# A change to a kernel

A Trainium2 kernel in raw Bass. Each change is traced through the code before it is run; then its result is given, and at the end why.

## The inputs

The reference program's inputs, by name, type and shape:

~~~text
x: float32 [4, 256, 256]
itok_B_1_2: int32 [4]
itok_B_17_1546: int32 [4]
_lenS: int32 [4]
L0_cond_W_down: float32 [3, 256, 128]
L0_cond_b_down: float32 [3, 128]
L0_cond_W_up: float32 [3, 128, 256]
L0_cond_b_up: float32 [3, 256]
L0_cond_gamma: float32 [3, 256]
L0_cond_beta: float32 [3, 256]
L1_cond_Wq: float32 [256, 256]
L1_cond_Wk: float32 [256, 256]
L1_cond_Wv: float32 [256, 256]
L1_cond_Wp: float32 [256, 256]
L1_cond_bp: float32 [256]
L1_cond_cW1: float32 [256, 1024]
L1_cond_cb1: float32 [1024]
L1_cond_cW2: float32 [1024, 256]
L1_cond_cb2: float32 [256]
L1_cond_mW1: float32 [512, 1024]
L1_cond_mb1: float32 [1024]
L1_cond_mW2: float32 [1024, 256]
L1_cond_mb2: float32 [256]
L2_cond_W_down: float32 [3, 256, 128]
L2_cond_b_down: float32 [3, 128]
L2_cond_W_up: float32 [3, 128, 256]
L2_cond_b_up: float32 [3, 256]
L2_cond_ln_w: float32 [3, 256]
L2_cond_ln_b: float32 [3, 256]
L3_cond_W_down: float32 [3, 256, 128]
L3_cond_b_down: float32 [3, 128]
L3_cond_W_up: float32 [3, 128, 256]
L3_cond_b_up: float32 [3, 256]
L3_cond_gamma: float32 [3, 256]
L3_cond_beta: float32 [3, 256]
~~~

## The kernel

This version passes the check below. Parts that the changes do not touch are left out, as marked.

~~~python
from contextlib import ExitStack
import concourse.bass as bass
from concourse import mybir
P = 128
F32 = mybir.dt.float32
F32R = mybir.dt.float32r
I32 = mybir.dt.int32
ALU = mybir.AluOpType
ACT = mybir.ActivationFunctionType
AX_X = mybir.AxisListType.X
B, S, V = 4, 256, 256
KF = V // P
TT = S // P
CB = 2
NC = B // CB
CT = CB * S
HT = 4 * V // P
E = 3
LN_EPS = 1e-5
HI, LO = 0, 1
PASSES = ((HI, HI), (HI, LO), (LO, HI))
PIECE = 512
RAW_SLOTS = 6
ADP_SLOTS = 4
HID_SLOTS = 3
RING = 6
LAYERS = (0, 2, 3)
BD = {0: 0, 2: 5, 3: 10}
GAMMA = {0: 1, 2: 6}
BETA = {0: 3, 2: 8}
EV = 11
CB1, MB1, BP, CB2, MB2 = 0, HT, 2 * HT, 2 * HT + KF, 2 * HT + 2 * KF
SV = 2 * HT + 3 * KF
def splitter(piece):
    kind, i = piece
    if kind == "x" or (kind == "adp" and i[0] == 0) or (kind == "mn" and i < 2):
        return "AV"
    return "P"
def order():
    o = []
    def split(kind, i):
        o.append(("W", (kind, i)))
    for b in range(2):
        split("x", b)
        split("adp", (0, b))
        o.append(("D", (0, b)))
    split("mn", 2)
    split("mn", 3)
    chain = [("D",), ("U",), ("N",), ("MN",), ("T",), ("Y",), ("S", "E", "V"), ("PT",), ("A",)]
    weights = iter(range(20))
    done = {("D", 0), ("D", 1)}
    for step in range(B + len(chain)):
        for k in reversed(range(len(chain))):
            b = step - k
            if not 0 <= b < B:
                continue
            for kind in chain[k]:
                if (kind, b) in done:
                    continue
                if kind == "MN":
                    if b < 2:
                        o.append(("MN", b))
                    continue
                if kind == "D":
                    split("x", b)
                    split("adp", (0, b))
                    if b == 2:
                        split("mn", 0)
                        split("mn", 1)
                o.append((kind, (0, b) if kind in "DUNT" else b))
        if step >= 1:
            for i in range(2 if step < 9 else 1):
                n = next(weights, None)
                if n is not None:
                    split("w", n)
    late = [("W", ("w", n)) for n in weights]
    adapters = [("W", ("adp", (l, b))) for c in range(NC) for b in range(CB * c, CB * c + CB) for l in (2, 3)]
    def tail(bs):
        seq = [("D", 2), ("U", 2), ("N", 2), ("T", 2), ("D", 3), ("U", 3), ("F", 3)]
        out = []
        for step in range(len(seq) + len(bs) - 1):
            for k in reversed(range(len(seq))):
                if 0 <= step - k < len(bs):
                    out.append((seq[k][0], (seq[k][1], bs[step - k])))
        return out
    for c in range(NC):
        fill = late + adapters[:4] if c == 0 else []
        work = tail(range(0, CB)) if c == 1 else []
        mlp = []
        for ht in range(HT):
            mlp.append([("H1", (c, ht))] + ([("CMS", (c, ht - 1))] if ht else []))
        mlp.append([("CMS", (c, HT - 1)), ("CE", c)])
        mlp.append([("H2A", (c, 0)), ("H2A", (c, 1)), ("H2A", (c, 2)), ("H2B", (c, 0))])
        for ht in range(1, HT):
            nxt = [("H2A", (c, ht + 2))] if ht + 2 < HT else []
            mlp.append([("H2B", (c, ht)), ("MOD", (c, ht - 1))] + nxt)
        mlp.append([("MOD", (c, HT - 1))] + [("ME", b) for b in range(CB * c, CB * c + CB)])
        per = -(-len(work) // (len(mlp) - 3)) if work else 0
        for i, group in enumerate(mlp):
            o.extend(group)
            for _ in range(2):
                if fill:
                    o.append(fill.pop(0))
            if i >= 1 and work:
                o.extend(work[:per])
                del work[:per]
            if c == 1 and 9 <= i and adapters[4:]:
                o.append(adapters.pop(4))
        o.extend(fill + work)
        if c == 0:
            adapters = adapters
    o.extend(adapters[4:])
    o.extend(tail(range(CB, B)))
    assert len(set(o)) == len(o)
    return o
def build(nc, roles, codes, xs, weights, adapters, expert_vecs, expert_rows, vecs, out):
    ORDER = order()
    PIECES = [(*i, splitter(i)) for kind, i in ORDER if kind == "W"]
    nth_of, seen = {}, {}
    for kind, i in ORDER:
        seen[kind] = seen.get(kind, 0) + 1
        nth_of[(kind, i)] = seen[kind]
    def nth(kind, i):
        return nth_of[(kind, i)]
    bank_of, before = {}, {}
    last, n = [None] * RING, 0
    for kind, i in ORDER:
        if kind in ("D", "U", "T", "MN", "Y", "V", "S", "PT", "A", "H1", "H2A"):
            bank_of[(kind, i)] = n % RING
            before[(kind, i)] = last[n % RING]
            last[n % RING] = (kind, i)
            n += 1
    def hid(phase, c, ht):
        return (c * 2 + phase) * HT + ht
    slot_of, split_count, prev_in_slot = {}, {}, {}
    users = [None] * RAW_SLOTS
    counts = {"AV": 0, "P": 0}
    for n, (kind, i, who) in enumerate(PIECES):
        slot_of[(kind, i)] = n % RAW_SLOTS
        prev_in_slot[(kind, i)] = users[n % RAW_SLOTS]
        users[n % RAW_SLOTS] = (kind, i)
    who_of = {(k, i): w for k, i, w in PIECES}
    for kind, i in ORDER:
# ... lines 144 to 146 left out
    use_of_slot = {}
    for n, (kind, i, _) in enumerate(PIECES):
        use_of_slot[(kind, i)] = n // RAW_SLOTS + 1
# ... lines 150 to 152 left out
    with ExitStack() as ctx:
        def sb(name, shape, dt=F32):
            return ctx.enter_context(nc.sbuf_tensor(name, shape, dt))
        def sem(name):
            return ctx.enter_context(nc.semaphore(name))
        raw = sb("raw", [P, RAW_SLOTS, PIECE])
# ... lines 159 to 162 left out
        adp = sb("adp", [P, 2, ADP_SLOTS, PIECE], F32R)
        mn = sb("mn", [P, 2, 2, KF, V], F32R)
        xin = sb("xin", [P, 2, 2, KF, S], F32R)
        xmid = sb("xmid", [P, 2, 2, KF, S], F32R)
        res = sb("res", [P, B, KF, S])
        qk = sb("qk", [P, 2, KF, S], F32R)
        vv = sb("vv", [P, 2, 2, TT, V], F32R)
        prob = sb("prob", [P, TT, S])
# ... lines 171 to 173 left out
        hidden_full = sb("hidden_full", [P, 2, CT])
# ... lines 175 to 177 left out
        yn = sb("yn", [P, 2, TT, V])
        full = sb("full", [P, KF, S])
        gb = sb("gb", [P, 2, 2, V])
        rows = sb("rows", [P, 2, 3, V], F32R)
        ones_row = sb("ones_row", [P, B, P], F32R)
        ident_r = sb("ident_r", [P, P], F32R)
        ident = ident_r[:, :].bitcast(F32)
        ev = sb("ev", [P, B, EV])
        sv = sb("sv", [P, SV])
# ... lines 187 to 202 left out
        ring = [ctx.enter_context(nc.psum_tensor(f"ring{i}", [P, 512], F32)) for i in range(RING)]
        acc = ctx.enter_context(nc.psum_tensor("acc", [P, KF, CT], F32))
        def bank(kind, i, two=2):
            return ring[bank_of[(kind, i)]][:, :].rearrange("p (a b) -> p a b", a=two)
        s_raw = [sem(f"raw_landed{i}") for i in range(RAW_SLOTS)]
        s_vec, s_code, s_rows = sem("vecs_landed"), sem("codes_landed"), sem("rows_landed")
        s_ev = sem("expert_vecs_landed")
        s_gb = [sem(f"gamma_beta_landed{i}") for i in range(2)]
        s_out = sem("out_landed")
        act_w, dve_w, pool_hi, pool_w = sem("act_W_hi"), sem("dve_W_lo"), sem("pool_W_hi"), sem("pool_W_lo")
        pool_zero, pool_const = sem("pool_zeros"), sem("pool_constants")
        dve_const, dve_rows, dve_link = sem("dve_constants"), sem("dve_rows"), sem("dve_link")
        pe = {k: sem(f"pe_{k}") for k in ("D", "U", "T", "MN", "Y", "V", "S", "PT", "A", "hidden", "hidden_used")}
        act = {k: sem(f"act_{k}") for k in ("D", "N", "T", "MN", "Y", "V", "E", "PT", "A", "hidden", "CE")}
# ... lines 217 to 220 left out
        def freed(step):
# ... lines 222 to 238 left out
            return [(act["hidden"], 2 * (m + 1))]
        def split_done(piece):
            return (dve_w if who_of[piece] == "AV" else pool_w), split_count[piece]
        def split_target(piece, part):
            kind, i = piece
            if kind == "x":
                return xin[:, part, i % 2, :, :].rearrange("p a b -> p (a b)")
            if kind == "adp":
                return adp[:, part, adp_slot[i], :]
            if kind == "mn":
                return w4[:, part, 2 * i:2 * i + 2, :].rearrange("p a b -> p (a b)")
            if i < 4:
                return w1[:, part, 2 * i:2 * i + 2, :, :].rearrange("p a b c -> p (a b c)")
            if i < 8:
                return w2[:, part, 2 * (i - 4):2 * (i - 4) + 2, :].rearrange("p a b -> p (a b)")
            if i < 16:
                return w3[:, part, i - 8, :, :].rearrange("p a b -> p (a b)")
            return w4[:, part, 2 * (i - 16):2 * (i - 16) + 2, :].rearrange("p a b -> p (a b)")
        def target_free(piece):
            kind, i = piece
            if kind == "x" and i >= 2:
                return [(pe["U"], nth("U", (0, i - 2)))]
            if kind == "adp" and adp_before[i]:
                return [(pe["U"], nth("U", adp_before[i]))]
            if kind == "w" and i >= 16:
                return [(pe["MN"], 2)]
            return []
        def layer_in(l, b, part):
            return (xmid if l == 3 else xin)[:, part, b % 2]
        def attn_of(b, part, kf):
            return attn[:, b // CB, part, kf, (b % CB) * S:(b % CB + 1) * S]
        def pair(kind, i, part):
            return {"MN": mn[:, part, i % 2], "Y": qk[:, part], "V": vv[:, part, i % 2],
                    "PT": probT[:, part]}[kind]
        def layer_out(l, b):
            return res[:, b] if l == 0 else full
        li = {l: n for n, l in enumerate(LAYERS)}
        block = ctx.enter_context(nc.Block())
        @block.sync
        def _(sp):
            role = [sp.value_load(roles[0:1, b:b + 1], min_val=0, max_val=E - 1) for b in range(B)]
            def load(kind, i):
                slot = slot_of[(kind, i)]
                if prev_in_slot[(kind, i)]:
                    sp.wait_ge(*split_done(prev_in_slot[(kind, i)]))
                if kind == "adp":
                    src = adapters[bass.ds(role[i[1]] + E * li[i[0]], 1), :, :].rearrange("o p n -> p (o n)")
                else:
                    src = weights[{"mn": 0, "w": 4}[kind] + i, :, :]
                sp.dma_start(raw[:, slot, :], src).then_inc(s_raw[slot], 16)
            def gamma_beta(b):
                if b >= 2:
                    sp.wait_ge(dve["F"], 2 * nth("F", (3, b - 2)))
                sp.dma_start(gb[:, b % 2, :, :].rearrange("p a v -> p (a v)"),
                             expert_rows[bass.ds(role[b], 1), 3 * V:5 * V].partition_broadcast(P)
                             .rearrange("p o n -> p (o n)")).then_inc(s_gb[b % 2], 16)
            for n, (kind, i, _) in enumerate(PIECES):
                if kind != "x":
                    load(kind, i)
                if n == 1:
                    for b in range(B):
                        sp.dma_start(ev[:, b, :], expert_vecs[bass.ds(role[b], 1), :, :]
                                     .rearrange("o p n -> p (o n)")).then_inc(s_ev, 16)
                    for b in range(B):
                        sp.dma_start(full[b:b + 1, :, :].rearrange("p a b -> p (a b)"),
                                     expert_rows[bass.ds(role[b], 1), 0:2 * V]).then_inc(s_rows, 16)
                        sp.dma_start(yn[b:b + 1, 0, 0, :],
                                     expert_rows[bass.ds(role[b], 1), 2 * V:3 * V]).then_inc(s_rows, 16)
                if n == 20:
                    gamma_beta(0)
                    gamma_beta(1)
            for kind, i in ORDER:
                if kind != "F":
                    continue
                b = i[1]
                for tt in range(TT):
                    sp.wait_ge(dve["F"], TT * (nth("F", i) - 1) + tt + 1)
                    sp.dma_start(out[b, tt * P:(tt + 1) * P, :], res[:, b, tt, :]).then_inc(s_out, 16)
                if b < 2:
                    gamma_beta(b + 2)
            sp.wait_ge(s_out, 16 * B * TT)
        @block.gpsimd
        def _(pool):
            link = [0]
            def step(ins):
                link[0] += 1
                ins.then_inc(pool_eps, 1)
                pool.wait_ge(pool_eps, link[0])
            eye = yn[:, 1, 0, 0:P]
            pool.memset(eye, 0.0).then_inc(pool_zero, 1)
            pool.memset(prob[:, :, :], 1.0).then_inc(pool_zero, 1)
            pool.memset(mhalf[:, :], -0.5).then_inc(pool_const, 1)
            pool.iota(feat_i[:, :], pattern=[[P, KF]], base=0, channel_multiplier=1).then_inc(pool_const, 1)
            pool.wait_ge(pool_zero, 2)
            pool.affine_select(out=eye, in_=eye, compare_op=ALU.not_equal, fill=1.0, base=0,
                               pattern=[[-1, P]], channel_multiplier=1).then_inc(pool_const, 1)
            for b in range(B):
                pool.affine_select(out=prob[:, b // 2, (b % 2) * P:(b % 2 + 1) * P],
                                   in_=prob[:, b // 2, (b % 2) * P:(b % 2 + 1) * P],
                                   compare_op=ALU.is_equal, fill=0.0, base=-b,
                                   pattern=[[0, P]], channel_multiplier=1).then_inc(pool_const, 1)
            for kind, i in ORDER:
                if kind == "W" and who_of[i] == "P":
                    slot = slot_of[i]
                    pool.wait_ge(s_raw[slot], 16 * use_of_slot[i])
                    for s, v in target_free(i):
                        pool.wait_ge(s, v)
                    pool.tensor_scalar(split_target(i, HI), raw[:, slot, :], 1.0, 0.0, ALU.mult, ALU.add)\
                        .then_inc(pool_hi, 1)
                    pool.wait_ge(pool_hi, split_count[i])
                    pool.tensor_tensor(split_target(i, LO), raw[:, slot, :], split_target(i, HI).bitcast(F32),
                                       ALU.subtract).then_inc(pool_w, 1)
                if kind == "U":
                    n = li[i[0]]
                    pool.wait_ge(dve["U"], nth("U", i))
                    pool.tensor_tensor(rstd[:, n, i[1], :], veps[:, n, i[1], :], mhalf[:, :], ALU.pow)\
                        .then_inc(pool_rstd, 1)
        @block.scalar
        def _(a):
            for b in range(B):
                slot = slot_of[("x", b)]
                if prev_in_slot[("x", b)]:
                    continue
                a.dma_start(raw[:, slot, :], xs[b, :, :]).then_inc(s_raw[slot], 16)
            a.dma_start(code_i[:, :], codes.partition_broadcast(P).rearrange("p o n -> p (o n)")).then_inc(s_code, 16)
            a.dma_start(sv[:, :], vecs).then_inc(s_vec, 16)
            late_x = [b for b in range(B) if prev_in_slot[("x", b)]]
            def gelu_pair(hi, whole, src, bias, done):
                a.activation(hi, src, ACT.Gelu, bias=bias).then_inc(done, 1)
                a.activation(whole, src, ACT.Gelu, bias=bias).then_inc(done, 1)
            for kind, i in ORDER:
                if kind == "W" and who_of[i] == "AV":
                    slot = slot_of[i]
                    a.wait_ge(s_raw[slot], 16 * use_of_slot[i])
                    for s, v in target_free(i):
                        a.wait_ge(s, v)
                    a.activation(split_target(i, HI), raw[:, slot, :], ACT.Copy).then_inc(act_w, 1)
                    for b in late_x:
                        if prev_in_slot[("x", b)] == i:
                            a.wait_ge(*split_done(i))
                            s2 = slot_of[("x", b)]
                            a.dma_start(raw[:, s2, :], xs[b, :, :]).then_inc(s_raw[s2], 16)
                elif kind == "D":
                    l, b = i
                    k = nth("D", i)
                    if k == 1:
                        a.wait_ge(s_ev, 16 * B)
# ... lines 386 to 463 left out
        def _(v):
            link = [0]
            def step(ins):
                link[0] += 1
                ins.then_inc(dve_link, 1)
                v.wait_ge(dve_link, link[0])
            v.wait_ge(pool_const, 3 + B)
            v.tensor_copy(ident_r[:, :], yn[:, 1, 0, 0:P]).then_inc(dve_rows, 1)
            v.tensor_copy(ones_row[:, :, :].rearrange("p b n -> p (b n)"),
                          prob[:, :, :].rearrange("p a b -> p (a b)")).then_inc(dve_const, 1)
            def bias_rows():
                v.memset(rows[:, :, :, :].bitcast(F32), 0.0).then_inc(dve_link, 1)
                link[0] += 1
                v.wait_ge(dve_link, link[0])
                v.wait_ge(s_rows, 32 * B)
                v.tensor_copy(rows[0:B, HI, 0:2, :], full[0:B, :, :]).then_inc(dve_link, 1)
                v.tensor_copy(rows[0:B, HI, 2, :], yn[0:B, 0, 0, :]).then_inc(dve_link, 1)
                link[0] += 2
                v.wait_ge(dve_link, link[0])
                step(v.tensor_tensor(rows[0:B, LO, 0:2, :], full[0:B, :, :], rows[0:B, HI, 0:2, :].bitcast(F32),
                                     ALU.subtract))
                v.tensor_tensor(rows[0:B, LO, 2, :], yn[0:B, 0, 0, :], rows[0:B, HI, 2, :].bitcast(F32),
                                ALU.subtract).then_inc(dve_rows, 1)
            def cms_biases():
                v.wait_ge(s_code, 16)
                v.wait_ge(s_vec, 16)
                step(v.tensor_copy(code_f[:, :], code_i[:, :]))
                step(v.tensor_copy(feat_f[:, :], feat_i[:, :]))
                for kf in range(KF):
                    step(v.tensor_scalar(cbias[:, kf, :], code_f[:, :], feat_f[:, kf:kf + 1],
                                         sv[:, CB2 + kf:CB2 + kf + 1], ALU.is_equal, ALU.add))
                    ins = v.tensor_scalar(rbias[:, kf, :], cbias[:, kf, :], sv[:, MB2 + kf:MB2 + kf + 1], None, ALU.add)
                    if kf == 0:
                        step(ins)
                ins.then_inc(dve_const, 1)
            for kind, i in ORDER:
                if kind == "W" and who_of[i] == "AV":
                    v.wait_ge(act_w, split_count[i])
                    v.tensor_tensor(split_target(i, LO), raw[:, slot_of[i], :], split_target(i, HI).bitcast(F32),
                                    ALU.subtract).then_inc(dve_w, 1)
                elif kind == "D":
                    k = nth("D", i)
                    if k == 1:
                        bias_rows()
                    v.wait_ge(act["D"], 2 * k)
                    v.tensor_tensor(act_h[:, k % 2, LO, :], act_full[:, :], act_h[:, k % 2, HI, :].bitcast(F32),
                                    ALU.subtract).then_inc(dve["D"], 1)
                elif kind == "U":
                    l, b = i
# ... lines 513 to 542 left out
                    v.tensor_copy(xmid[:, HI, b % 2], layer_out(l, b)[:, :, :]).then_inc(dve["T"], 1)
# ... lines 544 to 546 left out
                elif kind in ("MN", "Y", "V", "PT"):
                    v.wait_ge(act[kind], nth(kind, i))
                    v.tensor_tensor(pair(kind, i, LO), bank(kind, i), pair(kind, i, HI).bitcast(F32),
                                    ALU.subtract).then_inc(dve[kind], 1)
                elif kind == "S":
                    v.wait_ge(pe["S"], nth("S", i))
                    step(v.tensor_reduce(smax[:, i, :], bank("S", i), AX_X, ALU.max))
                    v.tensor_scalar(nmax[:, i, :], smax[:, i, :], -V ** -0.5, None, ALU.mult).then_inc(dve["max"], 1)
                elif kind == "E":
                    v.wait_ge(act["E"], TT * nth("E", i))
# ... lines 557 to 560 left out
                    if i == B - 1:
                        cms_biases()
# ... lines 563 to 565 left out
                        v.scalar_tensor_tensor(out=attn_of(i, LO, kf), in0=bank("A", i)[:, kf, :],
                                               scalar=sv[:, BP + kf:BP + kf + 1], in1=attn_of(i, HI, kf).bitcast(F32),
                                               op0=ALU.add, op1=ALU.subtract).then_inc(dve["A"], 1)
# ... lines 569 to 605 left out
                    v.tensor_scalar(res[:, i], res[:, i], 0.0, 1.0, ALU.max, ALU.min).then_inc(dve["ME"], 1)
# ... lines 607 to 609 left out
                elif kind == "F":
# ... lines 611 to 614 left out
                    v.wait_ge(s_gb[b % 2], 16 * (b // 2 + 1))
                    for tt in range(TT):
                        step(v.scalar_tensor_tensor(out=res[:, b, tt, :], in0=bank("U", i)[:, tt, :],
                                                    scalar=mv[:, n, b, tt, 0:1], in1=gb[:, b % 2, 0, :],
                                                    op0=ALU.subtract, op1=ALU.mult))
# ... lines 620 to 623 left out
        def _(t):
            def take(step):
                if before[step]:
                    for s, n in freed(before[step]):
                        t.wait_ge(s, n)
            def products(out, pairs):
                todo = [(lhs(p), rhs(q)) for lhs, rhs in pairs for p, q in PASSES]
                for n, (l, r) in enumerate(todo):
                    ins = t.matmul(out, l, r, start=(n == 0), stop=(n == len(todo) - 1))
                return ins
            for kind, i in ORDER:
# ... lines 635 to 649 left out
                elif kind == "U":
# ... lines 651 to 655 left out
                    for tt in range(TT):
                        o = bank("U", i)[:, tt, :]
                        t.matmul(o, ones_row[:, b, :], rows[:, HI, li[l], :], start=True, stop=False)
                        t.matmul(o, ones_row[:, b, :], rows[:, LO, li[l], :], start=False, stop=False)
# ... lines 660 to 773 left out
def kernel(**inputs):
# ... lines 775 to 779 left out
    def tiles(w):
        return w.reshape(w.shape[0] // P, P, w.shape[1]).transpose(1, 0, 2)
    def columns(*vecs):
        return np.concatenate([u.reshape(-1, P).T for u in vecs], axis=1)
    def cut(w):
        return w.reshape(P, -1, PIECE).transpose(1, 0, 2)
    def hidden_tiles(w):
        k, h = w.shape
        return w.reshape(k // P, P, h // P, P).transpose(1, 2, 0, 3).reshape(P, -1)
    weights = np.concatenate([
        np.stack([tiles(a["L1_cond_" + n].T if n != "Wp" else a["L1_cond_Wp"]).reshape(P, PIECE)
                  for n in ("Wq", "Wk", "Wv", "Wp")]),
        cut(hidden_tiles(a["L1_cond_cW1"])), cut(tiles(a["L1_cond_cW2"]).reshape(P, -1)),
        cut(hidden_tiles(a["L1_cond_mW1"])), cut(tiles(a["L1_cond_mW2"]).reshape(P, -1))])
    adapters = np.stack([
        np.concatenate([tiles(a[f"L{l}_cond_W_down"][e]).reshape(P, -1), a[f"L{l}_cond_W_up"][e]], axis=1)
        for l in LAYERS for e in range(E)])
    expert_vecs = np.stack([columns(
        a["L0_cond_b_down"][e], a["L0_cond_gamma"][e], a["L0_cond_beta"][e],
        a["L2_cond_b_down"][e], a["L2_cond_ln_w"][e], a["L2_cond_ln_b"][e],
        a["L3_cond_b_down"][e]) for e in range(E)])
    expert_rows = np.concatenate([a["L0_cond_b_up"], a["L2_cond_b_up"], a["L3_cond_b_up"],
                                  a["L3_cond_gamma"], a["L3_cond_beta"]], axis=1)
    vecs = columns(*(a["L1_cond_" + n] for n in ("cb1", "mb1", "bp", "cb2", "mb2")))
    xs = a["x"].transpose(0, 2, 1).reshape(B, KF, P, S).transpose(0, 2, 1, 3).reshape(B, P, KF * S)
    arrays = {
        "roles": a["itok_B_1_2"].reshape(1, B), "codes": a["itok_B_17_1546"].reshape(1, B),
        "xs": xs, "weights": weights, "adapters": adapters, "expert_vecs": expert_vecs,
# ... lines 808 to 810 left out
    args = [nc.dram_tensor(k, v.shape, mybir.dt.from_np(v.dtype), kind="ExternalInput").ap()
            for k, v in arrays.items()]
    out = nc.dram_tensor("out_x", out_shape, F32, kind="ExternalOutput").ap()
# ... lines 814 to 817 left out
~~~

## The check

Each version is built for the chip and then run in the instruction-level simulator with its race detector on. The run must end, and the outputs must be finite and agree with the reference within bounds. A version can fail by a data race, a semaphore race, a deadlock, NaN or inf, wrong values, a read of memory that it has not written, or a refusal by the build. The simulator fills memory that was never written with NaN and refuses most reads of bytes that still belong to an earlier tile.

## Change 1, to the kernel above

~~~diff
--- before.py
+++ after.py
@@ -18,6 +18,7 @@
 E = 3
 LN_EPS = 1e-5
 HI, LO = 0, 1
+LO_ROW = 32
 PASSES = ((HI, HI), (HI, LO), (LO, HI))
 PIECE = 512
 RAW_SLOTS = 6
@@ -33,87 +34,88 @@
 SV = 2 * HT + 3 * KF
 def splitter(piece):
     kind, i = piece
-    if kind == "x" or (kind == "adp" and i[0] == 0) or (kind == "mn" and i < 2):
+    if kind == "x" or (kind == "adp" and i[0] == 0) or (kind == "mn" and i >= 2):
         return "AV"
     return "P"
+def diagonals(chain, n):
+    for d in range(len(chain) + n - 1):
+        yield [(kind, d - k) for k in reversed(range(len(chain))) if 0 <= d - k < n for kind in chain[k]]
 def order():
     o = []
     def split(kind, i):
         o.append(("W", (kind, i)))
-    for b in range(2):
-        split("x", b)
-        split("adp", (0, b))
-        o.append(("D", (0, b)))
-    split("mn", 2)
-    split("mn", 3)
-    chain = [("D",), ("U",), ("N",), ("MN",), ("T",), ("Y",), ("S", "E", "V"), ("PT",), ("A",)]
+    split("mn", 0)
+    split("mn", 1)
+    split("x", 0)
+    split("adp", (0, 0))
+    split("x", 1)
+    o.append(("D", (0, 0)))
+    split("adp", (0, 1))
+    o.append(("ROWS", 0))
+    split("x", 2)
+    o.append(("D", (0, 1)))
     weights = iter(range(20))
-    done = {("D", 0), ("D", 1)}
-    for step in range(B + len(chain)):
-        for k in reversed(range(len(chain))):
-            b = step - k
-            if not 0 <= b < B:
-                continue
-            for kind in chain[k]:
-                if (kind, b) in done:
-                    continue
-                if kind == "MN":
-                    if b < 2:
-                        o.append(("MN", b))
-                    continue
-                if kind == "D":
-                    split("x", b)
-                    split("adp", (0, b))
-                    if b == 2:
-                        split("mn", 0)
-                        split("mn", 1)
-                o.append((kind, (0, b) if kind in "DUNT" else b))
-        if step >= 1:
-            for i in range(2 if step < 9 else 1):
-                n = next(weights, None)
-                if n is not None:
-                    split("w", n)
-    late = [("W", ("w", n)) for n in weights]
-    adapters = [("W", ("adp", (l, b))) for c in range(NC) for b in range(CB * c, CB * c + CB) for l in (2, 3)]
-    def tail(bs):
-        seq = [("D", 2), ("U", 2), ("N", 2), ("T", 2), ("D", 3), ("U", 3), ("F", 3)]
-        out = []
-        for step in range(len(seq) + len(bs) - 1):
-            for k in reversed(range(len(seq))):
-                if 0 <= step - k < len(bs):
-                    out.append((seq[k][0], (seq[k][1], bs[step - k])))
-        return out
+    for d, steps in enumerate(diagonals([("U",), ("N",), ("T",), ("Y",), ("S", "E", "V"), ("PT",), ("A",)], B)):
+        for kind, b in steps:
+            o.append((kind, (0, b) if kind in "UNT" else b))
+        if d == 0:
+            split("adp", (0, 2))
+            o.append(("D", (0, 2)))
+            split("x", 3)
+            split("mn", 2)
+            split("mn", 3)
+        if d == 1:
+            split("adp", (0, 3))
+            o.append(("D", (0, 3)))
+            o.append(("MN", 0))
+        if d == 2:
+            o.append(("MN", 1))
+        for _ in range(1 if d < 4 else 2):
+            split("w", next(weights))
+    o.append(("CB", 0))
+    later = [("W", ("w", n)) for n in weights] + [("W", ("adp", (l, b))) for b in range(CB) for l in (2, 3)]
+    last = [("W", ("adp", (l, b))) for b in range(CB, B) for l in (2, 3)]
+    def adapters(bs):
+        chain = [[("D", 2)], [("U", 2)], [("N", 2)], [("T", 2)], [("D", 3)], [("U", 3)], [("F", 3)]]
+        return [(kind, (l, bs[j])) for steps in diagonals(chain, len(bs)) for (kind, l), j in steps]
+    mlp = []
     for c in range(NC):
-        fill = late + adapters[:4] if c == 0 else []
-        work = tail(range(0, CB)) if c == 1 else []
-        mlp = []
+        ends = [("MOD", (c - 1, HT - 2)), ("MOD", (c - 1, HT - 1))] if c else []
         for ht in range(HT):
-            mlp.append([("H1", (c, ht))] + ([("CMS", (c, ht - 1))] if ht else []))
-        mlp.append([("CMS", (c, HT - 1)), ("CE", c)])
-        mlp.append([("H2A", (c, 0)), ("H2A", (c, 1)), ("H2A", (c, 2)), ("H2B", (c, 0))])
-        for ht in range(1, HT):
-            nxt = [("H2A", (c, ht + 2))] if ht + 2 < HT else []
-            mlp.append([("H2B", (c, ht)), ("MOD", (c, ht - 1))] + nxt)
-        mlp.append([("MOD", (c, HT - 1))] + [("ME", b) for b in range(CB * c, CB * c + CB)])
-        per = -(-len(work) // (len(mlp) - 3)) if work else 0
-        for i, group in enumerate(mlp):
-            o.extend(group)
-            for _ in range(2):
-                if fill:
-                    o.append(fill.pop(0))
-            if i >= 1 and work:
-                o.extend(work[:per])
-                del work[:per]
-            if c == 1 and 9 <= i and adapters[4:]:
-                o.append(adapters.pop(4))
-        o.extend(fill + work)
-        if c == 0:
-            adapters = adapters
-    o.extend(adapters[4:])
-    o.extend(tail(range(CB, B)))
+            use = [("CMS", (c, ht - 2))] if ht >= 2 else ends[ht:ht + 1]
+            mlp.append([("H1", (c, ht))] + use)
+            if c and ht == 1:
+                mlp[-1] += [("ME", b) for b in range(CB * (c - 1), CB * c)]
+        mlp.append([("H2A", (c, 0)), ("CMS", (c, HT - 2))])
+        mlp.append([("H2A", (c, 1)), ("CMS", (c, HT - 1)), ("CE", c)])
+        mlp.append([("H2A", (c, 2)), ("H2A", (c, 3))])
+        for ht in range(HT):
+            mlp.append([("H2B", (c, ht))])
+            if ht >= 2:
+                mlp[-1].append(("MOD", (c, ht - 2)))
+            if 1 <= ht and ht + 3 < HT:
+                mlp[-1].append(("H2A", (c, ht + 3)))
+    mlp.append([("MOD", (NC - 1, HT - 2))])
+    mlp.append([("MOD", (NC - 1, HT - 1))] + [("ME", b) for b in range(CB * (NC - 1), B)])
+    work = adapters(range(CB))
+    first = len(mlp) // 2 + 1
+    for n, group in enumerate(mlp):
+        o.extend(group)
+        if n > first and work:
+            left = len(mlp) - n
+            k = -(-len(work) // left)
+            o.extend(work[:k])
+            del work[:k]
+        for _ in range(2):
+            if later:
+                o.append(later.pop(0))
+        if n > first + 6 and last:
+            o.append(last.pop(0))
+    o.extend(later + work + last)
+    o.extend(adapters(range(CB, B)))
     assert len(set(o)) == len(o)
     return o
-def build(nc, roles, codes, xs, weights, adapters, expert_vecs, expert_rows, vecs, out):
+def build(nc, roles, codes, xs, weights, adapters0, adapters, expert_rows, vecs, out):
     ORDER = order()
     PIECES = [(*i, splitter(i)) for kind, i in ORDER if kind == "W"]
     nth_of, seen = {}, {}
@@ -132,21 +134,28 @@
             n += 1
     def hid(phase, c, ht):
         return (c * 2 + phase) * HT + ht
-    slot_of, split_count, prev_in_slot = {}, {}, {}
-    users = [None] * RAW_SLOTS
+    place_of, place_before, landing = {}, {}, {}
+    users, n = {}, 0
+    for kind, i, who in PIECES:
+        if kind == "x":
+            place = ("res", i)
+        elif kind == "mn" and i >= 2:
+            place = ("gb", i - 2)
+        else:
+            place = ("raw", n % RAW_SLOTS)
+            n += 1
+        place_of[(kind, i)] = place
+        before_it = users.setdefault(place, [])
+        place_before[(kind, i)] = before_it[-1] if before_it else None
+        before_it.append((kind, i))
+        landing[(kind, i)] = 16 * len(before_it)
     counts = {"AV": 0, "P": 0}
-    for n, (kind, i, who) in enumerate(PIECES):
-        slot_of[(kind, i)] = n % RAW_SLOTS
-        prev_in_slot[(kind, i)] = users[n % RAW_SLOTS]
-        users[n % RAW_SLOTS] = (kind, i)
+    split_count = {}
     who_of = {(k, i): w for k, i, w in PIECES}
     for kind, i in ORDER:
         if kind == "W":
             counts[who_of[i]] += 1
             split_count[i] = counts[who_of[i]]
-    use_of_slot = {}
-    for n, (kind, i, _) in enumerate(PIECES):
-        use_of_slot[(kind, i)] = n // RAW_SLOTS + 1
     adp_pieces = [i for k, i, _ in PIECES if k == "adp"]
     adp_slot = {i: n % ADP_SLOTS for n, i in enumerate(adp_pieces)}
     adp_before = {i: (adp_pieces[n - ADP_SLOTS] if n >= ADP_SLOTS else None) for n, i in enumerate(adp_pieces)}
@@ -155,7 +164,7 @@
             return ctx.enter_context(nc.sbuf_tensor(name, shape, dt))
         def sem(name):
             return ctx.enter_context(nc.semaphore(name))
-        raw = sb("raw", [P, RAW_SLOTS, PIECE])
+        raw = sb("raw", [P, RAW_SLOTS, PIECE + EV])
         w1 = sb("w1", [P, 2, HT, KF, P], F32R)
         w2 = sb("w2", [P, 2, HT, V], F32R)
         w3 = sb("w3", [P, 2, HT, 2 * KF, P], F32R)
@@ -178,7 +187,7 @@
         yn = sb("yn", [P, 2, TT, V])
         full = sb("full", [P, KF, S])
         gb = sb("gb", [P, 2, 2, V])
-        rows = sb("rows", [P, 2, 3, V], F32R)
+        rows = sb("rows", [P, 3, V], F32R)
         ones_row = sb("ones_row", [P, B, P], F32R)
         ident_r = sb("ident_r", [P, P], F32R)
         ident = ident_r[:, :].bitcast(F32)
@@ -206,7 +215,7 @@
             return ring[bank_of[(kind, i)]][:, :].rearrange("p (a b) -> p a b", a=two)
         s_raw = [sem(f"raw_landed{i}") for i in range(RAW_SLOTS)]
         s_vec, s_code, s_rows = sem("vecs_landed"), sem("codes_landed"), sem("rows_landed")
-        s_ev = sem("expert_vecs_landed")
+        s_x = [sem(f"x_landed{b}") for b in range(B)]
         s_gb = [sem(f"gamma_beta_landed{i}") for i in range(2)]
         s_out = sem("out_landed")
         act_w, dve_w, pool_hi, pool_w = sem("act_W_hi"), sem("dve_W_lo"), sem("pool_W_hi"), sem("pool_W_lo")
@@ -239,6 +248,16 @@
             return [(act["hidden"], 2 * (m + 1))]
         def split_done(piece):
             return (dve_w if who_of[piece] == "AV" else pool_w), split_count[piece]
+        def source(piece):
+            where, n = place_of[piece]
+            if where == "res":
+                return res[:, n].rearrange("p a b -> p (a b)")
+            if where == "gb":
+                return gb[:, n].rearrange("p a b -> p (a b)")
+            return raw[:, n, 0:PIECE]
+        def landed(piece):
+            where, n = place_of[piece]
+            return {"res": s_x, "gb": s_gb, "raw": s_raw}[where][n], landing[piece]
         def split_target(piece, part):
             kind, i = piece
             if kind == "x":
@@ -276,35 +295,45 @@
         block = ctx.enter_context(nc.Block())
         @block.sync
         def _(sp):
-            role = [sp.value_load(roles[0:1, b:b + 1], min_val=0, max_val=E - 1) for b in range(B)]
+            role = {}
             def load(kind, i):
-                slot = slot_of[(kind, i)]
-                if prev_in_slot[(kind, i)]:
-                    sp.wait_ge(*split_done(prev_in_slot[(kind, i)]))
+                piece = (kind, i)
+                if place_before[piece]:
+                    sp.wait_ge(*split_done(place_before[piece]))
                 if kind == "adp":
-                    src = adapters[bass.ds(role[i[1]] + E * li[i[0]], 1), :, :].rearrange("o p n -> p (o n)")
+                    l, b = i
+                    if b not in role:
+                        role[b] = sp.value_load(roles[0:1, b:b + 1], min_val=0, max_val=E - 1)
+                    if l == 0:
+                        dst = raw[:, place_of[piece][1], :]
+                        src = adapters0[bass.ds(role[b], 1), :, :].rearrange("o p n -> p (o n)")
+                    else:
+                        dst = source(piece)
+                        src = adapters[bass.ds(role[b] + E * (li[l] - 1), 1), :, :].rearrange("o p n -> p (o n)")
                 else:
+                    dst = source(piece)
                     src = weights[{"mn": 0, "w": 4}[kind] + i, :, :]
-                sp.dma_start(raw[:, slot, :], src).then_inc(s_raw[slot], 16)
+                s, _ = landed(piece)
+                sp.dma_start(dst, src).then_inc(s, 16)
             def gamma_beta(b):
                 if b >= 2:
                     sp.wait_ge(dve["F"], 2 * nth("F", (3, b - 2)))
+                else:
+                    sp.wait_ge(*split_done(("mn", 2 + b)))
                 sp.dma_start(gb[:, b % 2, :, :].rearrange("p a v -> p (a v)"),
                              expert_rows[bass.ds(role[b], 1), 3 * V:5 * V].partition_broadcast(P)
                              .rearrange("p o n -> p (o n)")).then_inc(s_gb[b % 2], 16)
-            for n, (kind, i, _) in enumerate(PIECES):
-                if kind != "x":
-                    load(kind, i)
-                if n == 1:
+            loads = [(kind, i) for kind, i, _ in PIECES if kind != "x"]
+            for piece in sorted(loads, key=lambda q: 0 if q in (("adp", (0, 0)), ("adp", (0, 1))) else 1):
+                if piece[0] == "mn" and piece[1] < 2:
+                    continue
+                load(*piece)
+                if piece == ("adp", (0, 2)):
+                    role[3] = sp.value_load(roles[0:1, 3:4], min_val=0, max_val=E - 1)
                     for b in range(B):
-                        sp.dma_start(ev[:, b, :], expert_vecs[bass.ds(role[b], 1), :, :]
-                                     .rearrange("o p n -> p (o n)")).then_inc(s_ev, 16)
-                    for b in range(B):
-                        sp.dma_start(full[b:b + 1, :, :].rearrange("p a b -> p (a b)"),
-                                     expert_rows[bass.ds(role[b], 1), 0:2 * V]).then_inc(s_rows, 16)
-                        sp.dma_start(yn[b:b + 1, 0, 0, :],
-                                     expert_rows[bass.ds(role[b], 1), 2 * V:3 * V]).then_inc(s_rows, 16)
-                if n == 20:
+                        sp.dma_start(hidden_full[b:b + 1, :, :].rearrange("p a b -> p (a b)")[:, 0:3 * V],
+                                     expert_rows[bass.ds(role[b], 1), 0:3 * V]).then_inc(s_rows, 16)
+                if piece == ("w", 16):
                     gamma_beta(0)
                     gamma_beta(1)
             for kind, i in ORDER:
@@ -326,27 +355,28 @@
                 pool.wait_ge(pool_eps, link[0])
             eye = yn[:, 1, 0, 0:P]
             pool.memset(eye, 0.0).then_inc(pool_zero, 1)
-            pool.memset(prob[:, :, :], 1.0).then_inc(pool_zero, 1)
+            pool.memset(prob[:, :, :], 0.0).then_inc(pool_zero, 1)
             pool.memset(mhalf[:, :], -0.5).then_inc(pool_const, 1)
             pool.iota(feat_i[:, :], pattern=[[P, KF]], base=0, channel_multiplier=1).then_inc(pool_const, 1)
             pool.wait_ge(pool_zero, 2)
             pool.affine_select(out=eye, in_=eye, compare_op=ALU.not_equal, fill=1.0, base=0,
                                pattern=[[-1, P]], channel_multiplier=1).then_inc(pool_const, 1)
             for b in range(B):
-                pool.affine_select(out=prob[:, b // 2, (b % 2) * P:(b % 2 + 1) * P],
-                                   in_=prob[:, b // 2, (b % 2) * P:(b % 2 + 1) * P],
-                                   compare_op=ALU.is_equal, fill=0.0, base=-b,
-                                   pattern=[[0, P]], channel_multiplier=1).then_inc(pool_const, 1)
+                part = prob[:, b // 2, (b % 2) * P:(b % 2 + 1) * P]
+                for n, row in enumerate((b, LO_ROW + b)):
+                    pool.wait_ge(pool_zero, 2 + n * (b + 1))
+                    pool.affine_select(out=part, in_=part, compare_op=ALU.not_equal, fill=1.0, base=-row,
+                                       pattern=[[0, P]], channel_multiplier=1)\
+                        .then_inc(pool_zero if n == 0 else pool_const, 1)
             for kind, i in ORDER:
                 if kind == "W" and who_of[i] == "P":
-                    slot = slot_of[i]
-                    pool.wait_ge(s_raw[slot], 16 * use_of_slot[i])
+                    pool.wait_ge(*landed(i))
                     for s, v in target_free(i):
                         pool.wait_ge(s, v)
-                    pool.tensor_scalar(split_target(i, HI), raw[:, slot, :], 1.0, 0.0, ALU.mult, ALU.add)\
+                    pool.tensor_scalar(split_target(i, HI), source(i), 1.0, 0.0, ALU.mult, ALU.add)\
                         .then_inc(pool_hi, 1)
                     pool.wait_ge(pool_hi, split_count[i])
-                    pool.tensor_tensor(split_target(i, LO), raw[:, slot, :], split_target(i, HI).bitcast(F32),
+                    pool.tensor_tensor(split_target(i, LO), source(i), split_target(i, HI).bitcast(F32),
                                        ALU.subtract).then_inc(pool_w, 1)
                 if kind == "U":
                     n = li[i[0]]
@@ -355,34 +385,29 @@
                         .then_inc(pool_rstd, 1)
         @block.scalar
         def _(a):
-            for b in range(B):
-                slot = slot_of[("x", b)]
-                if prev_in_slot[("x", b)]:
-                    continue
-                a.dma_start(raw[:, slot, :], xs[b, :, :]).then_inc(s_raw[slot], 16)
+            def load_x(b):
+                a.dma_start(res[:, b].rearrange("p a b -> p (a b)"), xs[b, :, :]).then_inc(s_x[b], 16)
+            load_x(0)
+            load_x(1)
+            for i in range(2):
+                s, _ = landed(("mn", i))
+                a.dma_start(source(("mn", i)), weights[i, :, :]).then_inc(s, 16)
+            load_x(2)
+            load_x(3)
+            a.dma_start(sv[:, :], vecs).then_inc(s_vec, 16)
             a.dma_start(code_i[:, :], codes.partition_broadcast(P).rearrange("p o n -> p (o n)")).then_inc(s_code, 16)
-            a.dma_start(sv[:, :], vecs).then_inc(s_vec, 16)
-            late_x = [b for b in range(B) if prev_in_slot[("x", b)]]
             def gelu_pair(hi, whole, src, bias, done):
                 a.activation(hi, src, ACT.Gelu, bias=bias).then_inc(done, 1)
                 a.activation(whole, src, ACT.Gelu, bias=bias).then_inc(done, 1)
             for kind, i in ORDER:
                 if kind == "W" and who_of[i] == "AV":
-                    slot = slot_of[i]
-                    a.wait_ge(s_raw[slot], 16 * use_of_slot[i])
+                    a.wait_ge(*landed(i))
                     for s, v in target_free(i):
                         a.wait_ge(s, v)
-                    a.activation(split_target(i, HI), raw[:, slot, :], ACT.Copy).then_inc(act_w, 1)
-                    for b in late_x:
-                        if prev_in_slot[("x", b)] == i:
-                            a.wait_ge(*split_done(i))
-                            s2 = slot_of[("x", b)]
-                            a.dma_start(raw[:, s2, :], xs[b, :, :]).then_inc(s_raw[s2], 16)
+                    a.activation(split_target(i, HI), source(i), ACT.Copy).then_inc(act_w, 1)
                 elif kind == "D":
                     l, b = i
                     k = nth("D", i)
-                    if k == 1:
-                        a.wait_ge(s_ev, 16 * B)
                     a.wait_ge(pe["D"], k)
                     if k >= 2:
                         a.wait_ge(dve["D"], k - 1)
@@ -472,18 +497,13 @@
             v.tensor_copy(ones_row[:, :, :].rearrange("p b n -> p (b n)"),
                           prob[:, :, :].rearrange("p a b -> p (a b)")).then_inc(dve_const, 1)
             def bias_rows():
-                v.memset(rows[:, :, :, :].bitcast(F32), 0.0).then_inc(dve_link, 1)
-                link[0] += 1
-                v.wait_ge(dve_link, link[0])
-                v.wait_ge(s_rows, 32 * B)
-                v.tensor_copy(rows[0:B, HI, 0:2, :], full[0:B, :, :]).then_inc(dve_link, 1)
-                v.tensor_copy(rows[0:B, HI, 2, :], yn[0:B, 0, 0, :]).then_inc(dve_link, 1)
-                link[0] += 2
-                v.wait_ge(dve_link, link[0])
-                step(v.tensor_tensor(rows[0:B, LO, 0:2, :], full[0:B, :, :], rows[0:B, HI, 0:2, :].bitcast(F32),
-                                     ALU.subtract))
-                v.tensor_tensor(rows[0:B, LO, 2, :], yn[0:B, 0, 0, :], rows[0:B, HI, 2, :].bitcast(F32),
-                                ALU.subtract).then_inc(dve_rows, 1)
+                step(v.memset(rows[:, :, :], 0.0))
+                v.wait_ge(s_rows, 16 * B)
+                landed_rows = hidden_full[0:B, :, :].rearrange("p a b -> p (a b)")[:, 0:3 * V]
+                flat = rows[:, :, :].rearrange("p l n -> p (l n)")
+                step(v.tensor_copy(flat[0:B, :], landed_rows))
+                v.tensor_tensor(flat[LO_ROW:LO_ROW + B, :], landed_rows, flat[0:B, :].bitcast(F32), ALU.subtract)\
+                    .then_inc(dve_rows, 1)
             def cms_biases():
                 v.wait_ge(s_code, 16)
                 v.wait_ge(s_vec, 16)
@@ -499,12 +519,12 @@
             for kind, i in ORDER:
                 if kind == "W" and who_of[i] == "AV":
                     v.wait_ge(act_w, split_count[i])
-                    v.tensor_tensor(split_target(i, LO), raw[:, slot_of[i], :], split_target(i, HI).bitcast(F32),
+                    if i[0] == "adp":
+                        step(v.tensor_copy(ev[:, i[1][1], :], raw[:, place_of[i][1], PIECE:PIECE + EV]))
+                    v.tensor_tensor(split_target(i, LO), source(i), split_target(i, HI).bitcast(F32),
                                     ALU.subtract).then_inc(dve_w, 1)
                 elif kind == "D":
                     k = nth("D", i)
-                    if k == 1:
-                        bias_rows()
                     v.wait_ge(act["D"], 2 * k)
                     v.tensor_tensor(act_h[:, k % 2, LO, :], act_full[:, :], act_h[:, k % 2, HI, :].bitcast(F32),
                                     ALU.subtract).then_inc(dve["D"], 1)
@@ -548,6 +568,10 @@
                     v.wait_ge(act[kind], nth(kind, i))
                     v.tensor_tensor(pair(kind, i, LO), bank(kind, i), pair(kind, i, HI).bitcast(F32),
                                     ALU.subtract).then_inc(dve[kind], 1)
+                elif kind == "ROWS":
+                    bias_rows()
+                elif kind == "CB":
+                    cms_biases()
                 elif kind == "S":
                     v.wait_ge(pe["S"], nth("S", i))
                     step(v.tensor_reduce(smax[:, i, :], bank("S", i), AX_X, ALU.max))
@@ -558,8 +582,6 @@
                     for tt in range(TT):
                         v.tensor_scalar(prob[:, tt, :], prob[:, tt, :], rsum[:, i, tt:tt + 1], None, ALU.mult)\
                             .then_inc(dve["E"], 1)
-                    if i == B - 1:
-                        cms_biases()
                 elif kind == "A":
                     v.wait_ge(act["A"], KF * nth("A", i))
                     for kf in range(KF):
@@ -655,8 +677,7 @@
                         t.wait_ge(dve_const, 1)
                     for tt in range(TT):
                         o = bank("U", i)[:, tt, :]
-                        t.matmul(o, ones_row[:, b, :], rows[:, HI, li[l], :], start=True, stop=False)
-                        t.matmul(o, ones_row[:, b, :], rows[:, LO, li[l], :], start=False, stop=False)
+                        t.matmul(o, ones_row[:, b, :], rows[:, li[l], :], start=True, stop=False)
                         for p in (HI, LO):
                             for kf in range(KF):
                                 t.matmul(o[:, kf * P:(kf + 1) * P], layer_in(l, b, p)[:, kf, tt * P:(tt + 1) * P],
@@ -794,17 +815,17 @@
     adapters = np.stack([
         np.concatenate([tiles(a[f"L{l}_cond_W_down"][e]).reshape(P, -1), a[f"L{l}_cond_W_up"][e]], axis=1)
         for l in LAYERS for e in range(E)])
-    expert_vecs = np.stack([columns(
+    adapters0 = np.stack([np.concatenate([adapters[e], columns(
         a["L0_cond_b_down"][e], a["L0_cond_gamma"][e], a["L0_cond_beta"][e],
         a["L2_cond_b_down"][e], a["L2_cond_ln_w"][e], a["L2_cond_ln_b"][e],
-        a["L3_cond_b_down"][e]) for e in range(E)])
+        a["L3_cond_b_down"][e])], axis=1) for e in range(E)])
     expert_rows = np.concatenate([a["L0_cond_b_up"], a["L2_cond_b_up"], a["L3_cond_b_up"],
                                   a["L3_cond_gamma"], a["L3_cond_beta"]], axis=1)
     vecs = columns(*(a["L1_cond_" + n] for n in ("cb1", "mb1", "bp", "cb2", "mb2")))
     xs = a["x"].transpose(0, 2, 1).reshape(B, KF, P, S).transpose(0, 2, 1, 3).reshape(B, P, KF * S)
     arrays = {
         "roles": a["itok_B_1_2"].reshape(1, B), "codes": a["itok_B_17_1546"].reshape(1, B),
-        "xs": xs, "weights": weights, "adapters": adapters, "expert_vecs": expert_vecs,
+        "xs": xs, "weights": weights, "adapters0": adapters0, "adapters": adapters[E:],
         "expert_rows": expert_rows, "vecs": vecs}
     arrays = {f"in_{k}": np.ascontiguousarray(v) for k, v in arrays.items()}
     nc = bacc.Bacc("TRN2", target_bir_lowering=False, num_devices=1, dynamic_dma_scratch_size=1024)
~~~

### Trace

1. The hunks, in order.
- Constants: `LO_ROW = 32`. `splitter` moves `mn` 2,3 to ACT/DVE and `mn` 0,1 to Pool.
- `order()` is rewritten. It adds the steps `ROWS` and `CB`, runs H1/CMS and H2B/MOD two apart, and opens four H2A ahead. This sets ring banks and every `nth`.
- Places: `x` lands in `res[b]`, `mn` 2,3 in `gb`, the rest in `raw` (now 523 wide). New names include `landing`, `s_x`, `source` and `landed`.
- `rows` becomes [P,3,V], with hi on partitions b and lo on 32+b.
- SP: loads are sorted, roles are loaded lazily, bias rows land in `hidden_full`, and `gamma_beta` waits on the `mn` splits.
- Pool: one-hot rows are built by two selects per b.
- ACT: DMAs for x, mn0, mn1, sv and codes; the `s_ev` wait goes.
- DVE: `bias_rows`, the `ev` copy, and where `cms_biases` runs.
- PE: one bias matmul. Host: `adapters0` and `adapters[E:]`.

2. Pool selects. The memsets bring `pool_zero` to 2. For b=0 the first select waits 2 and raises it to 3; the second waits `2 + 1*(0+1)` = 3. For b=3 the first raises it to 6 and the second waits 6. `pool_const` gets 3 + 4 = 7, as `v.wait_ge(pool_const, 3 + B)` asks. `not_equal` with base -row fills 1.0 on partitions b and 32+b only. Counts and values hold.

3. Bias rows. `hidden_full` holds 2*512 = 1024 floats per partition, and 768 are used. Four DMAs give 64, and the wait is `16 * B` = 64. Both inputs of the subtract start at partition 0 and the output starts at 32, so the inputs share a quadrant. The matmul sums hi at b and lo at 32+b. `v.memset(rows[:, :, :], 0.0)` has lost its bitcast to F32; the Trainium skill does not say whether a builder accepts float32r there. That stays an open build risk.

4. `ev`. DVE waits `act_w`, and ACT had waited for the landing. `step(v.tensor_copy(ev...))` completes before the `dve_w` increment that PE needs for D, and ACT's D waits `pe["D"]`. The removed `s_ev` wait is thus replaced, provided PE's left-out D lines wait for the split as the helper `split_done` suggests.

5. Prologue order: mn0, mn1, x0, adp00, x1, D00, adp01, ROWS, x2, D01, U0. ACT's x2 waits `pe["U"]` >= 1 before ACT's own D01. Does U0 on PE need ACT's D01? PE runs D01's matmuls on x1 and adp01, both split earlier, into a fresh bank. U0 then needs D00's activation, the rows and adp00. No cycle here.
Attention banks: D00 0, D01 1, U0 2, D02 3, U1 4, D03 5, MN0 0, T0 1, U2 2, MN1 3, Y0 4, T1 5, U3 0. U2 reuses U0's bank after N0, which is earlier in the order. The later diagonals behave alike: S1 takes U3's bank after N3, and V3 takes S2's after E2.

6. Hidden slots. There are three. H1(1,0) is m=16 and needs m=13, MOD(0,5), in group 18, which is earlier. H1(1,1) needs MOD(0,6), in group 19. H2B(0,3) is m=11 and needs m=8, MOD0, in the group before the one where MOD1 sits. All are earlier.

7. MLP ring banks with adapter work interleaved. Each chunk gives 8+1+1+1+8 = 19 groups, so `len(mlp)` = 40 and `first` = 21. `work` has 14 steps: D20, U20, D21, N20, U21, T20, N21, D30, T21, U30, D31, F30, U31, F31. At n=22, `k = ceil(14/18)` = 1, and it stays 1 (at n=31, ceil(5/9)). So n=27 takes T20, 28 N21, 29 D30, 30 T21, 31 U30, 32 D31, 33 F30.
Chunk 1 groups:
- n=27: H2A0, CMS6
- n=28: H2A1, CMS7, CE
- n=29: H2A2, H2A3
- n=30: H2B0
- n=31: H2B1, H2A4
- n=32: H2B2, MOD0, H2A5
- n=33: H2B3, MOD1, H2A6

8. Ring users, with r the bank of H2A0: H2A0 r, T20 r+1, H2A1 r+2, H2A2 r+3, H2A3 r+4, D30 r+5, T21 r, H2A4 r+1, U30 r+2, H2A5 r+3, D31 r+4. (N and F take no bank.) T21 reuses H2A0's bank, and H2B0 is earlier. U30 reuses H2A1's, and H2B1 is earlier. H2A5 reuses H2A2's, and H2B2 is earlier. D31 reuses the bank of H2A3, whose H2B3 comes in the next group.

9. Does `take` really wait for that? `before[("D",(3,1))]` = `("H2A",(1,3))`. `freed` is partly left out, but its last line returns `(act["hidden"], 2 * (m + 1))`, the gelu pair of that hidden tile. With m = hid(1,1,3) = 27 the wait is 56. That gelu reads the bank after H2B(1,3) finishes the sum. H2B(1,3) stands behind D31 in PE's own program, so PE waits on ACT for a result that needs a later PE instruction. ACT is held too: its D(3,1) waits `pe["D"]`. This is a cycle on every schedule.

10. `gb`. The `mn` 2 landing takes `s_gb[0]` to 16 and `gamma_beta(0)` takes it to 32. F keeps `v.wait_ge(s_gb[b % 2], 16 * (b // 2 + 1))`, which is 16 for b=0 and is already met by the weight piece. For b=2 it is 32, which `gamma_beta(0)` already meets, and nothing printed orders F(3,2)'s read after `gamma_beta(2)`. That is a genuine data race, but F(3,2) stands after D31 at n=32, and DVE is stuck at D31.

11. Adapter slots. Pool's adp(3,2) at n=29 waits for U30 at n=31, and adp(3,3) at n=31 waits for U31. PE's path to either needs nothing later from Pool, so no second cycle forms.

12. Weighing: the ring cycle at D(3,1) is certain and is met before the stale `s_gb` threshold can act. The float32r memset is only a possible refusal. The forecast is a hang in chunk 1 of the MLP, with the `gb` race behind it.

Verdict before the run: it deadlocks (chance of passing: 3 in 100).

### Result

The version was refused by the build.

~~~text
AssertionError: memset: ap has dtype dt.float32r, which MEMSET cannot write (the compiler back end fails NEFF generation with NCC_IXCG864, an ISA check); memset a float32 bitcast of the access pattern instead, ap.bitcast(dt.float32), which fills it with the constant's float32 bits (a float32r matmul truncates the low 12 mantissa bits of whatever the tile holds)
  line 835, in kernel: build(nc, *args, out)
  line 488, in build: @block.vector
  line 572, in _: bias_rows()
  line 500, in bias_rows: step(v.memset(rows[:, :, :], 0.0))
~~~

## Trying a fix

Step 3 left this open: the refused MEMSET is line 500, where `rows` is float32r. Restoring `.bitcast(F32)` cures it. Two faults behind it are mended too: step 9's ring cycle, by raising `first` to 22, and step 10's stale `s_gb` threshold, by adding 16.

~~~diff
--- before.py
+++ after.py
@@ -99,5 +99,5 @@
     mlp.append([("MOD", (NC - 1, HT - 1))] + [("ME", b) for b in range(CB * (NC - 1), B)])
     work = adapters(range(CB))
-    first = len(mlp) // 2 + 1
+    first = len(mlp) // 2 + 2
     for n, group in enumerate(mlp):
         o.extend(group)
@@ -498,5 +498,5 @@
                           prob[:, :, :].rearrange("p a b -> p (a b)")).then_inc(dve_const, 1)
             def bias_rows():
-                step(v.memset(rows[:, :, :], 0.0))
+                step(v.memset(rows[:, :, :].bitcast(F32), 0.0))
                 v.wait_ge(s_rows, 16 * B)
                 landed_rows = hidden_full[0:B, :, :].rearrange("p a b -> p (a b)")[:, 0:3 * V]
@@ -635,5 +635,5 @@
                     k = nth("F", i)
                     v.wait_ge(pool_rstd, nth("U", i))
-                    v.wait_ge(s_gb[b % 2], 16 * (b // 2 + 1))
+                    v.wait_ge(s_gb[b % 2], 16 * (b // 2 + 2))
                     for tt in range(TT):
                         step(v.scalar_tensor_tensor(out=res[:, b, tt, :], in0=bank("U", i)[:, tt, :],
~~~

The memset writes float32. D(3,1) moves to group 33 and takes D(3,0)'s bank; H2A(1,6) takes H2A(1,3)'s, after H2B(1,3). Later ring users also follow their predecessors' last readers. `s_gb` waits become 32 and 48, counting the weight piece. Pool's adapter splits move one group and still wait on reachable U steps. The remaining risk is a left-out wait that assumes the old order; the printed parts favour a pass. Chance of passing: 77 in 100.

The patched version passed the check.

The pass bears out the memset cure. No run tested the `first` or `s_gb` hunk alone, and the patched version was not run on a chip. It cures the fault and keeps the merged bias matmul, and moves the adapter work one group later: it starts at group 23, not 22. The lines placing H2A three ahead might be mended instead, but no run tried that. "Pool's adapter splits move one group" holds for the four in `last`; those in `later` stay.

## Why change 1 failed

The rule that decides the case comes from the build's message: a memset cannot write an operand whose dtype is float32r. The builder checks it while recording the instruction, so no semaphore value or schedule plays a part. Before the change the view on that operand protected the line: it counted as float32 while the tile itself stayed float32r for the matmul.

On a chip. The build refuses this version, so no program exists and nothing reaches a chip.

The trace in hindsight. Step 3 saw the right line, "has lost its bitcast to F32", but left it open, and step 12 ranked it below the hang as "only a possible refusal". The removed line had carried the bitcast on this operand, with `rows` declared F32R both times, which pointed to a requirement. A build refusal also comes before any hang or race, so it had to be settled first.

The ring cycle of steps 8 and 9 and the stale `s_gb` threshold of step 10 recount correctly, but the refused version never reached a simulation, so no run showed them. The patched version changes both places: D(3,1) now comes after H2B(1,3) and no longer takes the bank of H2A(1,3), and F waits for the gamma/beta landing as well as the weight piece. Its pass does not show what either hunk was worth alone.

To carry over. When an edit adds or rewrites a memset on a float32r tile, check that the output operand does not itself count as float32r; a float32 bitcast meets this. Rank a memset whose output is float32r as a build refusal, ahead of any hang or race found further on.
